# A change to a kernel

A Trainium2 kernel in raw Bass. Each change is traced through the code before it is run; then its result is given, and at the end why.

## The inputs

From the reference program:

~~~python
kernel_name = 'mk_seq_postln_d1_jaxref_r8_1ed4a5'
~~~

The reference program's inputs, by name, type and shape:

~~~text
L0_attn_u: float32 [32, 256, 128]
L0_attn_a_params: float32 [64]
L0_attn_B_w: float32 [128, 128]
L0_attn_C_w: float32 [128, 128]
L0_attn_D: float32 [128]
L0_ffn_router_w: float32 [128, 8]
L0_ffn_router_b: float32 [8]
L0_ffn_sw1: float32 [128, 256]
L0_ffn_sb1: float32 [256]
L0_ffn_sw2: float32 [256, 128]
L0_ffn_sb2: float32 [128]
L0_ffn_rw1: float32 [8, 128, 256]
L0_ffn_rb1: float32 [8, 256]
L0_ffn_rw2: float32 [8, 256, 128]
L0_ffn_rb2: float32 [8, 128]
~~~

## The kernel

This version passes the check below. Parts that the changes do not touch are left out, as marked.

~~~python
from contextlib import ExitStack
import numpy as np
import concourse.bass as bass
from concourse import mybir
F32 = mybir.dt.float32
BF16 = mybir.dt.bfloat16
I32 = mybir.dt.int32
U32 = mybir.dt.uint32
ALU = mybir.AluOpType
ACT = mybir.ActivationFunctionType
AX = mybir.AxisListType.X
P = 128
SEQ = 256
NSEQ = 32
T = NSEQ * SEQ
GT = 512
NG = T // GT
TPG = GT // P
SPG = GT // SEQ
NT = T // P
E = 8
HB = 2
HID = HB * P
PT = 2 * TPG
NP = NG // 2
PAIRS = [(a, b) for a in range(E) for b in range(a + 1, E)]
NB = len(PAIRS)
BLK = 128
NBLK = (T + NB * (BLK - 1)) // BLK
CAP = T + BLK
NULL = NB * CAP
ROW = 260
X_AT, S_AT, P_AT, I_AT = 0, P, 2 * P, 2 * P + 2
WROW = HID + HB
M9 = E + 1
EPS = 1e-5
TAB = 10 + 8 * 5
LAG = 6
DW, DZ, BATCH = 8, 16, 4
SMALL, BIG = 9, 2 + 2 * E + 2 * PT
def shape_constants():
    n = np.arange(P)
    p = np.arange(P)
    k = np.where(p <= 64, p, p - 64)
    im = p > 64
    edge = (p == 0) | (p == 64)
    ang = 2 * np.pi * np.outer(n, k) / P
    cos, sin = np.cos(ang), np.sin(ang)
    sin[:, edge] = 0
    to_basis = np.where(im, -sin, cos)
    to_turned = np.where(im, -cos, -sin)
    to_turned[:, edge] = 0
    m = np.where(edge, 1.0, 2.0)
    from_basis = np.where(im, -sin, cos) * m / P
    from_turned = np.where(im, -cos, -sin) * m / P
    from_turned[:, edge] = 0
    omega = np.zeros((P, P))
    omega[:63] = -2 * np.sin(2 * np.pi * np.outer(np.arange(1, 64), k) / P)
    omega[:, edge] = 0
    key = 2.0 ** (E - 1 - np.arange(E))
    codes = np.array([key[a] + key[b] for a, b in PAIRS])
    words = np.array([a * E + b for a, b in PAIRS])
    start = np.arange(NB) * CAP
    step = np.zeros((P, 3))
    step[:NB, 0] = start
    step[:NB, 1] = np.append(np.diff(words), 0)
    upto = np.zeros((P, NB))
    upto[:NB] = np.triu(np.ones((NB, NB)))
    blocks = np.tile(np.arange(NBLK), (P, 1))
    null = np.full((P, 1), NULL * 64 + words[-1])
    parts = {"ident": np.eye(P), "omega": omega, "to_basis": to_basis, "to_turned": to_turned,
             "from_basis": from_basis, "from_turned": from_turned,
             "before": np.triu(np.ones((P, P)), 1),
             "key": np.tile(key, (P, 1)), "codes": np.tile(codes, (P, 1)), "start": np.tile(start, (P, 1)),
             "step": step, "upto": upto, "blocks": blocks, "first": blocks * 64 * BLK + words[0], "null": null}
    where, at = {}, 0
    for name, part in parts.items():
        where[name] = (at, at + part.shape[1])
        at += part.shape[1]
    consts = np.concatenate(list(parts.values()), axis=1).astype(np.float32)
    pads = np.zeros((BLK, ROW), np.float32)
    pads[:, I_AT] = np.full(BLK, T, np.int32).view(np.float32)
    return consts, pads, where
def build(nc, consts, pads, u, a_params, B_w, C_w, D, router_w, router_b, sw1, sb1, sw2, sb2, rw1, rb1, rw2, rb2, out):
    where = shape_constants()[2]
    NCONST = where["null"][1]
    x_d = u.rearrange("b s d -> (b s) d").rearrange("(g t p) d -> g p t d", p=P, t=TPG)
    out_d = out.rearrange("b s d -> (b s) d")
    rows_d = nc.dram_tensor("slot_rows", (NULL + BLK + 1, ROW), F32).ap()
    pairs_d = nc.dram_tensor("pair_weights", (E * E, P, 2, WROW), F32).ap()
    with ExitStack() as ctx:
        def sb(name, shape, dt=F32):
            return ctx.enter_context(nc.sbuf_tensor(name, shape, dt))
        def sem(name):
            return ctx.enter_context(nc.semaphore(name))
        def sems(name, n):
            return [sem(f"{name}{i}") for i in range(n)]
        bank = [ctx.enter_context(nc.psum_tensor(f"bank{i}", [P, 512], F32)) for i in range(8)]
        ps_xT, ps_x1T, ps_b1, ps_b2, ps_r, ps_misc, ps_sh, ps_sy = bank
        ps_lg = ps_misc[:, 0:PT * E]
        ps_rank = ps_misc[:, PT * E:PT * E + (PT + 1) * NB]
        ps_w9T = ps_misc[0:PT * M9, PT * E + (PT + 1) * NB:PT * E + (PT + 1) * NB + P]
        ps_t, ps_h, ps_y = bank[0:2], (bank[2:4], bank[4:6]), bank[6:8]
        cst = sb("cst", [P, NCONST])
        def const(name):
            return cst[:, where[name][0]:where[name][1]]
        ident = const("ident")
# ... lines 108 to 123 left out
        before = sb("before", [P, P], BF16)
# ... lines 125 to 138 left out
        pay = sb("pay", [P, NT, ROW])
# ... lines 140 to 160 left out
        chosen = [sb(f"chosen{i}", [P, PT + 1, NB], BF16) for i in range(2)]
        rank = sb("rank", [P, PT, NB])
        hrank = sb("hrank", [P, PT, NB])
        carry = sb("carry", [P, 2, NB])
        slots = sb("slots", [P, PT])
        sidx = sb("sidx", [P, NT], U32)
        bt = sb("bt", [NB, 6])
        bti = sb("bti", [NB, 2], I32)
        bcmp = sb("bcmp", [NB, NBLK])
        bword = sb("bword", [1, NBLK])
        btab = sb("btab", [1, NBLK], I32)
        pad_at = sb("pad_at", [1, NB], I32)
        wb = [sb(f"wb{i}", [P, 2, WROW]) for i in range(DW)]
        xt = [sb(f"xt{i}", [P, P]) for i in range(2)]
        hid = [sb(f"hid{i}", [P, 2, HB, P]) for i in range(2)]
# ... lines 176 to 180 left out
        small_in, w_in, null_in = sem("small_in"), sem("w_in"), sem("null_in")
        set_pe, set_act, set_dve, set_pool, tab = (sem(n) for n in ("set_pe", "set_act", "set_dve", "set_pool", "tab"))
        x_in = sems("x_in", 4)
        xT_ps, uT_sb, b_ps, z_sb, run_sb, rot_sb, r_ps = (
            sem(n) for n in ("xT_ps", "uT_sb", "b_ps", "z_sb", "run_sb", "rot_sb", "r_ps"))
        stats, aggr, mv_sb, pow_sb, rstd_sb, x1_sb, x1T_ps, x1T_sb = (
            sem(n) for n in ("stats", "aggr", "mv_sb", "pow_sb", "rstd_sb", "x1_sb", "x1T_ps", "x1T_sb"))
        lg_ps, lg_sb, lgs_sb, ex_sb, route, bins_sb, w9_sb, w9T_ps, w9T_sb, meta_sb = (
            sem(n) for n in ("lg_ps", "lg_sb", "lgs_sb", "ex_sb", "route", "bins_sb", "w9_sb", "w9T_ps", "w9T_sb", "meta_sb"))
        rank_ps, rank_sb, hrank_sb, slots_sb, slot_sb = (
            sem(n) for n in ("rank_ps", "rank_sb", "hrank_sb", "slots_sb", "slot_sb"))
        sh_ps, sh_sb, sy_ps, xs_sb, scattered = (sem(n) for n in ("sh_ps", "sh_sb", "sy_ps", "xs_sb", "scattered"))
        pad_sb, table, tab_pe, tab_sb, tab_step, pads_in = (
            sem(n) for n in ("pad_sb", "table", "tab_pe", "tab_sb", "tab_step", "pads_in"))
        xs_in, wb_in, pair_in = sems("xs_in", DW), sems("wb_in", DW), sem("pair_in")
        xsT_ps, xt_sb, h_ps, h_sb, y_ps, z1_sb, y_sb, st_sb, ag_sb, mvb_sb, rstdb_sb, yo_sb = (
            sem(n) for n in ("xsT_ps", "xt_sb", "h_ps", "h_sb", "y_ps", "z1_sb", "y_sb", "st_sb", "ag_sb", "mvb_sb",
                             "rstdb_sb", "yo_sb"))
        y_out = sems("y_out", DZ)
        block = ctx.enter_context(nc.Block())
        def group(i, lag):
            return i - lag if 0 <= i - lag < NG else None
        def reused(eng, s, count):
            if count > 0:
                eng.wait_ge(s, count)
        STEPS = range(-1, NG + LAG + 1)
        def row(n):
            return pay[:, n % NT, :]
        def word(eng, n):
            return eng.value_load(btab[0:1, n:n + 1], min_val=0, max_val=NULL * 64 + 63)
        @block.sync
        def _(sp):
            small = [(cst[:, :], consts), (bw[:, :], B_w), (cw[:, :], C_w),
                     (apar[:, :], a_params.rearrange("(p o) -> p o", o=1)),
                     (dcol[:, :], D.rearrange("(p o) -> p o", o=1)),
                     (rw[:, :], router_w), (rbias[:, :], router_b.partition_broadcast(P)),
# ... lines 217 to 219 left out
            def load(g):
                reused(sp, xT_ps, g - 3)
                sp.dma_start(xg[g % 4][:, :, :], x_d[g]).then_inc(x_in[g % 4], 16)
            for dst, src in small:
                sp.dma_start(dst, src).then_inc(small_in, 16)
            for g in range(4):
                load(g)
# ... lines 227 to 231 left out
            for dst, src in big:
                sp.dma_start(dst, src).then_inc(w_in, 16)
            sp.wait_ge(set_pool, 1)
            for t in range(PT):
                sp.dma_start(rb9[t * M9:t * M9 + E, t, :], rb2).then_inc(w_in, 16)
                sp.dma_start(rb9[t * M9 + E:(t + 1) * M9, t, :], sb2.rearrange("(o d) -> o d", o=1)).then_inc(w_in, 16)
            sp.dma_start(rows_d[NULL:NULL + BLK, :], pads).then_inc(null_in, 16)
            sp.wait_ge(w_in, BIG * 16)
            sp.wait_ge(set_act, 4)
            for g in range(4, NG):
                load(g)
                a = g - 4
                if a < E - 1:
                    mine = pairs_d[a * E + a + 1:(a + 1) * E].rearrange("n p k c -> p n k c")
                    sp.dma_start(mine[:, :, 0, :], wall[:, a:a + 1, :].to_broadcast([P, E - 1 - a, WROW])).then_inc(pair_in, 16)
                    sp.dma_start(mine[:, :, 1, :], wall[:, a + 1:E, :]).then_inc(pair_in, 16)
            sp.wait_ge(pad_sb, 1)
            for e in range(NB // 2):
                at = sp.value_load(pad_at[0:1, e:e + 1], min_val=e * CAP, max_val=(e + 1) * CAP - BLK)
                sp.dma_start(rows_d[bass.ds(at, BLK), :], pads).then_inc(pads_in, 16)
            def fetch_weights(n, at):
                reused(sp, h_sb, 2 * (n - DW + 1))
                sp.dma_start(wb[n % DW][:, :, :], pairs_d[bass.ds(at & (E * E - 1), 1)]
                             .rearrange("o p k c -> (o p) k c")).then_inc(wb_in[n % DW], 16)
            def fetch_rows(n, at):
                if n >= NT:
                    sp.wait_ge(y_out[(n - NT) % DZ], ((n - NT) // DZ + 1) * 16)
                sp.dma_start(row(n), rows_d[bass.ds(at >> 6, BLK), :]).then_inc(xs_in[n % DW], 16)
            sp.wait_ge(table, 1)
            sp.wait_ge(pair_in, 2 * (E - 1) * 16)
            for n in range(DW):
                fetch_weights(n, word(sp, n))
            sp.wait_ge(scattered, NT * 16)
            sp.wait_ge(pads_in, NB * 16)
            sp.wait_ge(null_in, 16)
            for n in range(DW):
                fetch_rows(n, word(sp, n))
            for n in range(DW, NBLK):
                at = word(sp, n)
                fetch_weights(n, at)
                fetch_rows(n, at)
            for q in range(DZ):
                sp.wait_ge(y_out[q], len(range(q, NBLK, DZ)) * 16)
        @block.tensor
        def _(pe):
            mm = pe.matmul
            pe.wait_ge(small_in, SMALL * 16)
            mm(ps_b1[:, 0:1], const("omega")[0:63, :], apar[0:63, :], start=True, stop=True).then_inc(set_pe, 1)
            mm(ps_b2[:, 0:P], bw[:, :], const("to_basis"), start=True, stop=True)
            mm(ps_b2[:, P:2 * P], bw[:, :], const("to_turned"), start=True, stop=True)
            pe.transpose(ps_b2[:, 2 * P:3 * P], cw[:, :], ident).then_inc(set_pe, 1)
            pe.wait_ge(set_act, 1)
            mm(ps_x1T[:, 0:P], const("from_basis"), cwT[:, :], start=True, stop=True)
            mm(ps_x1T[:, P:2 * P], const("from_turned"), cwT[:, :], start=True, stop=True).then_inc(set_pe, 1)
            pe.transpose(ps_misc[:, 0:(E + 1) * HB], b1r[:, :], ident[0:(E + 1) * HB, 0:(E + 1) * HB]).then_inc(set_pe, 1)
            def inputs(g):
                pe.wait_ge(x_in[g % 4], g // 4 * 16 + 16)
                reused(pe, uT_sb, g)
                for t in range(TPG):
                    last = pe.transpose(ps_xT[:, t * P:(t + 1) * P], xg[g % 4][:, t, :], ident)
                last.then_inc(xT_ps, 1)
            def to_state(g):
                pe.wait_ge(uT_sb, g + 1)
                if g == 0:
                    pe.wait_ge(set_act, 2)
                    pe.wait_ge(tab, 2)
                reused(pe, z_sb, g)
                mm(ps_b1[:, :], g1T[:, :], uT[g % 2][:, :], start=True, stop=True)
                mm(ps_b2[:, :], g2T[:, :], uT[g % 2][:, :], start=True, stop=True).then_inc(b_ps, 1)
            def from_state(g):
                pe.wait_ge(rot_sb, g + 1)
                if g == 0:
                    pe.wait_ge(set_act, 3)
                    pe.wait_ge(set_dve, 1)
                reused(pe, x1_sb, g)
                for t in range(TPG):
                    c = slice(t * P, (t + 1) * P)
                    mm(ps_r[:, c], hc[g % 2][:, c], m1T[:, :], start=True, stop=False)
                    mm(ps_r[:, c], hs[g % 2][:, c], m2T[:, :], start=False, stop=False)
                    last = mm(ps_r[:, c], uT[g % 2][:, c], skip[:, :], start=False, stop=True)
                last.then_inc(r_ps, 1)
            def turned_rows(g):
                pe.wait_ge(x1_sb, g + 1)
                if g == 0:
                    pe.wait_ge(set_act, 3)
                reused(pe, x1T_sb, g)
                for t in range(TPG):
                    last = pe.transpose(ps_x1T[:, t * P:(t + 1) * P], pay[:, g * TPG + t, X_AT:X_AT + P], ident)
                last.then_inc(x1T_ps, 1)
            def logits(g):
                pe.wait_ge(x1T_sb, g + 1)
                if g == 0:
                    pe.wait_ge(set_act, 4)
                if g % 2 == 0:
                    reused(pe, lg_sb, g // 2)
                else:
                    reused(pe, w9T_sb, g // 2)
                for t in range(TPG):
                    at = (g % 2 * TPG + t) * E
                    last = mm(ps_lg[:, at:at + E], x1T[:, (g * TPG + t) * P:(g * TPG + t + 1) * P], rw[:, :],
                              start=True, stop=True)
                last.then_inc(lg_ps, 1)
            def ranks(j):
                pe.wait_ge(bins_sb, j + 1)
                c = chosen[j % 2]
                mm(ps_rank, before[:, :], c[:, :, :].rearrange("p t e -> p (t e)"), start=True, stop=False)
                for t in range(PT):
                    last = mm(ps_rank[:, (t + 1) * NB:(PT + 1) * NB].rearrange("p (t e) -> p t e", e=NB), allones[:, :],
                              c[:, t, :].unsqueeze(1).to_broadcast([P, PT - t, NB]), start=False, stop=t == PT - 1)
                last.then_inc(rank_ps, 1)
            def turned_weights(j):
                pe.wait_ge(w9_sb, j + 1)
                pe.wait_ge(rank_sb, j + 1)
                pe.transpose(ps_w9T, w9[:, :, :].rearrange("p t e -> p (t e)"), ident).then_inc(w9T_ps, 1)
            def shared_first(v):
                if v == 0:
                    pe.wait_ge(w_in, BIG * 16)
                reused(pe, sh_sb, v)
                for b in range(HB):
                    last = mm(ps_sh[:, b * 2 * P:(b + 1) * 2 * P], s1[:, b * P:(b + 1) * P], x1T[:, v * 2 * P:(v + 1) * 2 * P],
                              start=True, stop=True)
                last.then_inc(sh_ps, 1)
            def shared_second(v):
                g, j = v // 2, v // 4
                pe.wait_ge(sh_sb, v + 1)
                pe.wait_ge(w9T_sb, j + 1)
                if v % 2 == 0:
                    reused(pe, xs_sb, g)
                for t in range(2):
                    o = ps_sy[:, (v % 2 * 2 + t) * P:(v % 2 * 2 + t + 1) * P]
                    for b in range(HB):
                        mm(o, hsb[v % 2][:, b, t * P:(t + 1) * P], s2[:, b, :], start=b == 0, stop=False)
                    last = mm(o, w9T[j % 2][:, :], rb9[:, v % 4 * 2 + t, :], start=False, stop=True)
                last.then_inc(sy_ps, 1)
            for i in STEPS:
                s = group(i, LAG)
                if group(i, 0) is not None:
                    to_state(i)
                if s is not None:
                    shared_first(2 * s)
                if group(i, 1) is not None:
                    from_state(i - 1)
                if group(i, -1) is not None:
                    inputs(i + 1)
                if s is not None:
                    if s % 2 == 0:
                        turned_weights(s // 2)
                    if s == NG - 1:
                        pe.transpose(ps_xT[0:NB, 0:P], carry[:, NP % 2, :], ident).then_inc(tab_pe, 1)
                    shared_first(2 * s + 1)
                    if s == NG - 1:
                        pe.wait_ge(tab_sb, 1)
                        mm(ps_xT[0:NB, P:P + 1], const("upto")[0:NB, :], bt[:, 1:2], start=True, stop=True).then_inc(tab_pe, 1)
                    shared_second(2 * s)
                    if s == NG - 1:
                        pe.wait_ge(tab_sb, 2)
                        mm(ps_xT[0:1, 2 * P:2 * P + NBLK], bt[:, 3:4], bcmp[:, :], start=True, stop=True).then_inc(tab_pe, 1)
                if group(i, 3) is not None:
                    logits(i - 3)
                if i % 2 and group(i, 5) is not None:
                    ranks((i - 5) // 2)
                if s is not None:
                    shared_second(2 * s + 1)
                if group(i, 2) is not None:
                    turned_rows(i - 2)
            pe.wait_ge(z_sb, NG)
            pe.wait_ge(x1_sb, NG)
            pe.wait_ge(x1T_sb, NG)
            pe.wait_ge(sh_sb, 2 * NG)
            pe.wait_ge(xs_sb, NG)
            pe.wait_ge(table, 1)
            def turn(n):
                pe.wait_ge(xs_in[n % DW], n // DW * 16 + 16)
                reused(pe, xt_sb, n - 1)
                pe.transpose(ps_t[n % 2][:, 0:P], row(n)[:, X_AT:X_AT + P], ident).then_inc(xsT_ps, 1)
            def first_layer(n):
                v = n % 2
                pe.wait_ge(wb_in[n % DW], (n // DW + 1) * 16)
                pe.wait_ge(xt_sb, n + 1)
                reused(pe, h_sb, 2 * (n - 1))
                for k in range(2):
                    for b in range(HB):
                        last = mm(ps_h[v][k][:, b * P:(b + 1) * P], wb[n % DW][:, k, b * P:(b + 1) * P], xt[v][:, :], start=True, stop=True)
                    last.then_inc(h_ps, 1)
            def second_layer(n, experts):
                v = n % 2
                reused(pe, y_sb, n - 1)
                for k in range(2):
                    pe.wait_ge(h_sb, 2 * n + k + 1)
                    for b in range(HB):
                        w = w2all[:, bass.ds(experts[k], 1), b, :].rearrange("p o d -> p (o d)")
                        last = mm(ps_y[v][:, k * P:(k + 1) * P], hid[v][:, k, b, :], w, start=b == 0, stop=b == HB - 1)
                last.then_inc(y_ps, 1)
# ... lines 425 to 436 left out
        def _(pool):
            pool.memset(rb9[:, :, :], 0.0).then_inc(set_pool, 1)
            pool.memset(half[:, :], -0.5)
            pool.iota(pay[:, :, I_AT:I_AT + 1].bitcast(I32), pattern=[[P, NT], [1, 1]], base=0,
                      channel_multiplier=1).then_inc(set_pool, 1)
            pool.memset(pay[:, :, I_AT + 1:ROW], 0.0).then_inc(set_pool, 1)
            def inverse_root(g):
                v = g % 2
                pool.wait_ge(mv_sb, g + 1)
                reused(pool, x1_sb, g - 1)
                if g == 0:
                    pool.wait_ge(set_pool, 3)
                pool.tensor_tensor(rstd[v][:, :], ve[v][:, :], half[:, :], ALU.pow).then_inc(pow_sb, 1)
                pool.wait_ge(pow_sb, g + 1)
                pool.tensor_tensor(nbias[v][:, :], nm[v][:, :], rstd[v][:, :], ALU.mult).then_inc(rstd_sb, 1)
            def scatter(g):
                pool.wait_ge(slot_sb, g // 2 + 1)
                pool.wait_ge(meta_sb, g // 2 + 1)
                pool.wait_ge(xs_sb, g + 1)
                for t in range(g * TPG, (g + 1) * TPG):
                    pool.indirect_dma_start(rows_d, bass.IndirectOffsetOnAxis(ap=sidx[:, t:t + 1], axis=0),
                                            pay[:, t, :], None).then_inc(scattered, 16)
            for i in STEPS:
                if group(i, LAG + 1) is not None:
                    scatter(i - LAG - 1)
                if group(i, 1) is not None:
                    inverse_root(i - 1)
            def inverse_roots(m):
                pool.wait_ge(mvb_sb, m + 1)
                reused(pool, yo_sb, BATCH * (m - 3))
                k = min(BATCH, NBLK - BATCH * m)
                pool.tensor_tensor(rstdb[m % 4][:, 0:k], veb[m % 2][:, 0:k], half[:, 0:k], ALU.pow).then_inc(rstdb_sb, 1)
            def put(n):
                pool.wait_ge(yo_sb, n + 1)
                pool.indirect_dma_start(out_d, bass.IndirectOffsetOnAxis(ap=row(n)[:, I_AT:I_AT + 1].bitcast(U32), axis=0),
                                        z[n % DZ], None, bounds_check=T - 1, oob_is_err=False).then_inc(y_out[n % DZ], 16)
            inverse_roots(0)
            for n in range(NBLK):
                put(n)
                if n % BATCH == BATCH - 2 and n + 2 < NBLK:
                    inverse_roots(n // BATCH + 1)
        @block.scalar
        def _(act):
# ... lines 480 to 489 left out
            def input_columns(g):
                act.wait_ge(xT_ps, g + 1)
                reused(act, r_ps, g - 1)
                act.copy(uT[g % 2][:, :], ps_xT[:, :]).then_inc(uT_sb, 1)
            def row_columns(g):
                act.wait_ge(x1T_ps, g + 1)
                act.copy(x1T[:, g * GT:(g + 1) * GT], ps_x1T[:, :]).then_inc(x1T_sb, 1)
            def normalise(g):
                act.wait_ge(rstd_sb, g + 1)
                for t in range(TPG):
                    last = act.activation(pay[:, g * TPG + t, X_AT:X_AT + P], ps_r[:, t * P:(t + 1) * P], ACT.Identity,
                                          bias=nbias[g % 2][:, t:t + 1], scale=rstd[g % 2][:, t:t + 1])
                last.then_inc(x1_sb, 1)
            def shared_hidden(v):
                act.wait_ge(sh_ps, v + 1)
                reused(act, sy_ps, v - 1)
                for b in range(HB):
                    last = act.activation(hsb[v % 2][:, b, :], ps_sh[:, b * 2 * P:(b + 1) * 2 * P], ACT.Gelu, bias=sb1c[:, b:b + 1])
                last.then_inc(sh_sb, 1)
            def weight_columns(j):
                act.wait_ge(w9T_ps, j + 1)
                reused(act, sy_ps, 4 * (j - 1))
                act.copy(w9T[j % 2][:, :], ps_w9T).then_inc(w9T_sb, 1)
            def exponents(j):
                act.wait_ge(lgs_sb, j + 1)
                reused(act, meta_sb, j)
                act.activation(ex[:, :, :], lgx[:, :, :], ACT.Exp).then_inc(ex_sb, 1)
            def pad(first, last):
                act.wait_ge(pad_sb, 1)
                for e in range(first, last):
                    at = act.value_load(pad_at[0:1, e:e + 1], min_val=e * CAP, max_val=(e + 1) * CAP - BLK)
                    act.dma_start(rows_d[bass.ds(at, BLK), :], pads).then_inc(pads_in, 16)
            for i in STEPS:
                s = group(i, LAG)
                if s is not None:
                    shared_hidden(2 * s)
                if i % 2 and group(i, 5) is not None:
                    exponents((i - 5) // 2)
                if group(i, -1) is not None:
                    input_columns(i + 1)
                if s is not None:
                    if s % 2 == 0:
                        weight_columns(s // 2)
                    shared_hidden(2 * s + 1)
                    if s >= NG - 2:
                        pad(NB // 2 + 4 * (s - NG + 2), NB // 2 + 4 * (s - NG + 3))
                if group(i, 1) is not None:
                    normalise(i - 1)
                if group(i, 2) is not None:
                    row_columns(i - 2)
            pad(NB // 2 + 8, NB)
            def columns(n):
                act.wait_ge(xsT_ps, n + 1)
                reused(act, h_ps, 2 * (n - 1))
                act.copy(xt[n % 2][:, :], ps_t[n % 2][:, 0:P]).then_inc(xt_sb, 1)
            def hidden(n):
                v = n % 2
                reused(act, y_ps, n - 1)
                for k in range(2):
                    act.wait_ge(h_ps, 2 * n + k + 1)
                    for b in range(HB):
                        last = act.activation(hid[v][:, k, b, :], ps_h[v][k][:, b * P:(b + 1) * P], ACT.Gelu,
                                              bias=wb[n % DW][:, k, HID + b:HID + b + 1])
                    last.then_inc(h_sb, 1)
            columns(0)
            for n in range(NBLK):
                if n + 1 < NBLK:
                    columns(n + 1)
                hidden(n)
        @block.vector
        def _(dve):
            TT = dve.tensor_tensor
            def linker(s, inc=1):
                n = [0]
                def link(ins):
                    n[0] += inc
                    ins.then_inc(s, inc)
                    dve.wait_ge(s, n[0])
                return link, n
            link, links = linker(tab)
            dve.wait_ge(small_in, SMALL * 16)
            link(dve.tensor_scalar(lam[:, 7:8], dcol[:, :], 1.0, None, ALU.add))
            dve.tensor_scalar(skip[:, :], ident, lam[:, 7:8], None, ALU.mult)
            dve.tensor_copy(before[:, :], const("before"))
# ... lines 574 to 577 left out
            dve.memset(w9[:, :, E], 1.0)
            dve.tensor_copy(carry[:, 0, :], const("start")).then_inc(set_dve, 1)
            dve.wait_ge(set_pe, 1)
            link(dve.tensor_copy(lam[:, 2:3], ps_b1[:, 0:1]))
# ... lines 582 to 610 left out
            def seqs(a):
                return a.rearrange("p (s t) -> p s t", s=SPG)
            def in_turns(*chains):
                chains = list(chains)
                while chains:
                    for c in list(chains):
                        if next(c, chains) is chains:
                            chains.remove(c)
            def rotated(g):
                dve.wait_ge(b_ps, g + 1)
                TT(seqs(z1), seqs(ps_b1[:, :]), cos2, ALU.mult)
                yield
                TT(seqs(z2), seqs(ps_b2[:, :]), sin2, ALU.mult).then_inc(z_sb, 1)
                yield
                dve.wait_ge(z_sb, g + 1)
                for q in range(SPG):
                    c = slice(q * SEQ, (q + 1) * SEQ)
                    last = dve.tensor_tensor_scan(run[:, c], z1[:, c], z2[:, c], 0.0, op0=ALU.add, op1=ALU.add)
                last.then_inc(run_sb, 1)
                yield
                dve.wait_ge(run_sb, g + 1)
                reused(dve, r_ps, g - 1)
                TT(seqs(hc[g % 2][:, :]), seqs(run), cos2, ALU.mult)
                yield
                TT(seqs(hs[g % 2][:, :]), seqs(run), sin2, ALU.mult).then_inc(rot_sb, 1)
                yield
            def moments(g):
                v = g % 2
                dve.wait_ge(r_ps, g + 1)
                for t in range(TPG):
                    last = dve.bn_stats(st[v][:, t, :], ps_r[:, t * P:(t + 1) * P])
                last.then_inc(stats, 1)
                yield
                dve.wait_ge(stats, g + 1)
                for t in range(TPG):
                    last = dve.bn_aggr(mv[v][:, t, :], st[v][:, t, :])
                last.then_inc(aggr, 1)
                yield
                dve.wait_ge(aggr, g + 1)
                reused(dve, rstd_sb, g - 1)
                dve.tensor_scalar(ve[v][:, :], mv[v][:, :, 1], EPS, None, ALU.add)
                dve.tensor_scalar(nm[v][:, :], mv[v][:, :, 0], -1.0, None, ALU.mult).then_inc(mv_sb, 1)
                yield
            routed = [0]
            def chained(ins):
                routed[0] += 1
                ins.then_inc(route, 1)
                return routed[0]
            keys = const("key").unsqueeze(1).to_broadcast(per_e)
            codes = const("codes").unsqueeze(1).to_broadcast(per_bin)
            def over_e(a):
                return a.unsqueeze(2).to_broadcast(per_e)
            def choose(j):
                lgs = lgx[:, :, 0:E]
                dve.wait_ge(lg_ps, 2 * j + 2)
                TT(lg[:, :, :], ps_lg.rearrange("p (t e) -> p t e", e=E), rbias[:, :].unsqueeze(1).to_broadcast(per_e),
                   ALU.add).then_inc(lg_sb, 1)
                yield
                dve.wait_ge(lg_sb, j + 1)
# ... lines 670 to 710 left out
            def weigh(j):
                dve.wait_ge(ex_sb, j + 1)
                k = chained(dve.reduce_sum(rc[:, 4, :], ex[:, :, 0:E], AX))
                yield
                dve.wait_ge(route, k)
                k = chained(dve.reciprocal(rc[:, 5, :], rc[:, 4, :]))
                yield
                dve.wait_ge(route, k)
                k = chained(TT(w12[:, :, :], ex[:, :, E:E + 2], rc[:, 5, :].unsqueeze(2).to_broadcast([P, PT, 2]), ALU.mult))
                yield
                dve.wait_ge(route, k)
                reused(dve, w9T_ps, j)
                TT(wt[:, 0, :, :], hot[:, 0, :, :], over_e(w12[:, :, 1]), ALU.mult)
                k = chained(TT(wt[:, 1, :, :], hot[:, 1, :, :], over_e(w12[:, :, 0]), ALU.mult))
                yield
                tiles = slice(j * PT, (j + 1) * PT)
                dve.tensor_copy(pay[:, tiles, P_AT], w12[:, :, 1])
                k2 = chained(dve.tensor_copy(pay[:, tiles, P_AT + 1], w12[:, :, 0]))
                yield
                dve.wait_ge(route, k)
                TT(w9[:, :, 0:E], wt[:, 0, :, :], wt[:, 1, :, :], ALU.add).then_inc(w9_sb, 1)
                yield
                dve.wait_ge(route, k2)
                dve.copy_predicated(pay[:, tiles, P_AT], swap[:, :], w12[:, :, 0])
                dve.copy_predicated(pay[:, tiles, P_AT + 1], swap[:, :], w12[:, :, 1]).then_inc(meta_sb, 1)
                yield
            def slotted(j):
                dve.wait_ge(rank_ps, j + 1)
                ps = ps_rank.rearrange("p (t e) -> p t e", e=NB)
                TT(rank[:, :, :], ps[:, 0:PT, :], carry[:, j % 2, :].unsqueeze(1).to_broadcast(per_bin), ALU.add)
                yield
                TT(carry[:, 1 - j % 2, :], ps[:, PT, :], carry[:, j % 2, :], ALU.add).then_inc(rank_sb, 1)
                yield
                dve.wait_ge(rank_sb, j + 1)
                if j == NP - 1:
                    dve.tensor_copy(pad_at[:, :], carry[0:1, NP % 2, :]).then_inc(pad_sb, 1)
                TT(hrank[:, :, :], chosen[j % 2][:, 0:PT, :], rank[:, :, :], ALU.mult).then_inc(hrank_sb, 1)
                yield
                dve.wait_ge(hrank_sb, j + 1)
                dve.reduce_sum(slots[:, :], hrank[:, :, :], AX).then_inc(slots_sb, 1)
                yield
                dve.wait_ge(slots_sb, j + 1)
                dve.tensor_copy(sidx[:, j * PT:(j + 1) * PT], slots[:, :]).then_inc(slot_sb, 1)
                yield
            def summed(g):
                dve.wait_ge(sy_ps, 2 * g + 2)
                tiles = slice(g * TPG, (g + 1) * TPG)
                TT(pay[:, tiles, S_AT:S_AT + P], ps_sy[:, :].rearrange("p (t d) -> p t d", d=P), pay[:, tiles, X_AT:X_AT + P],
                   ALU.add).then_inc(xs_sb, 1)
                yield
            def block_table():
                tlink, _ = linker(tab_step)
                cnt, nb, upto, v1 = (bt[:, k:k + 1] for k in range(4))
                stp = const("step")[0:NB, :]
                dve.wait_ge(tab_pe, 1)
                tlink(TT(cnt, ps_xT[0:NB, 0:1], stp[:, 0:1], ALU.subtract))
                tlink(dve.tensor_scalar(bti[:, 0:1], cnt, float(BLK - 1), None, ALU.add))
                tlink(dve.tensor_scalar(bti[:, 1:2], bti[:, 0:1], 7, None, ALU.logical_shift_right))
                dve.tensor_copy(nb, bti[:, 1:2]).then_inc(tab_sb, 1)
                dve.wait_ge(tab_sb, 1)
                tlink(dve.tensor_scalar(bt[:, 4:5], nb, -64.0 * BLK, 64.0 * CAP, ALU.mult, ALU.add))
                tlink(TT(v1, bt[:, 4:5], stp[:, 1:2], ALU.add))
                dve.wait_ge(tab_pe, 2)
                tlink(dve.tensor_copy(upto, ps_xT[0:NB, P:P + 1]))
                dve.tensor_scalar(bcmp[:, :], const("blocks")[0:NB, :], upto, None, ALU.is_ge).then_inc(tab_sb, 1)
                dve.wait_ge(tab_pe, 3)
                tlink(TT(bword[:, :], ps_xT[0:1, 2 * P:2 * P + NBLK], const("first")[0:1, :], ALU.add))
                dve.tensor_scalar(btab[:, :], bword[:, :], const("null")[0:1, :], None, ALU.min).then_inc(table, 1)
            pair = [iter(())]
            def some(chain, n):
                for _ in range(n):
                    if next(chain, chain) is chain:
                        return
                    yield
            for i in STEPS:
                if i % 2 == 0 and group(i, 4) is not None:
                    first = []
                    if group(i, 0) is not None:
                        first.append(rotated(i))
# ... lines 790 to 793 left out
                    if group(i, LAG) is not None:
                        later.append(slotted((i - LAG) // 2))
                    in_turns(*later)
                    pair[0] = choose((i - 4) // 2)
                    in_turns(some(pair[0], 4))
                elif i % 2 and group(i, 5) is not None:
                    chains = [pair[0]]
                    if group(i, 0) is not None:
                        chains.append(rotated(i))
                    in_turns(*chains)
                    later = [weigh((i - 5) // 2)]
                    if group(i, 1) is not None:
                        later.append(moments(i - 1))
                    in_turns(*later)
                else:
                    if group(i, 0) is not None:
                        in_turns(rotated(i))
                    later = []
                    if group(i, 1) is not None:
                        later.append(moments(i - 1))
                    if i % 2 == 0 and group(i, LAG) is not None:
                        later.append(slotted((i - LAG) // 2))
                    in_turns(*later)
                if group(i, LAG) is not None:
                    if i - LAG == NG - 1:
                        block_table()
                    in_turns(summed(i - LAG))
            def mix(n):
                v, x, o = n % 2, row(n), z[n % DZ]
                if n >= DZ:
                    dve.wait_ge(y_out[n % DZ], n // DZ * 16)
                dve.wait_ge(y_ps, n + 1)
                dve.scalar_tensor_tensor(out=o, in0=ps_y[v][:, 0:P], scalar=x[:, P_AT:P_AT + 1], in1=x[:, S_AT:S_AT + P],
                                         op0=ALU.mult, op1=ALU.add).then_inc(z1_sb, 1)
                yield
                dve.wait_ge(z1_sb, n + 1)
                dve.scalar_tensor_tensor(out=o, in0=ps_y[v][:, P:2 * P], scalar=x[:, P_AT + 1:P_AT + 2], in1=o,
                                         op0=ALU.mult, op1=ALU.add).then_inc(y_sb, 1)
                yield
            def stats_of(n):
# ... lines 834 to 841 left out
                if k == BATCH - 1 or n == NBLK - 1:
                    dve.wait_ge(ag_sb, n + 1)
                    reused(dve, rstdb_sb, m - 1)
                    dve.tensor_scalar(veb[m % 2][:, 0:k + 1], mvb[m % 4][:, 0:k + 1, 1], EPS, None, ALU.add).then_inc(mvb_sb, 1)
                    yield
            def normalise_out(n):
                m, k = n // BATCH, n % BATCH
                dve.wait_ge(rstdb_sb, m + 1)
                dve.tensor_scalar(z[n % DZ], z[n % DZ], mvb[m % 4][:, k, 0:1], rstdb[m % 4][:, k:k + 1],
                                  ALU.subtract, ALU.mult).then_inc(yo_sb, 1)
                yield
            for n in range(1, NBLK + 2):
# ... lines 854 to 863 left out
_INS = ['L0_attn_u', 'L0_attn_a_params', 'L0_attn_B_w', 'L0_attn_C_w', 'L0_attn_D', 'L0_ffn_router_w', 'L0_ffn_router_b',
        'L0_ffn_sw1', 'L0_ffn_sb1', 'L0_ffn_sw2', 'L0_ffn_sb2', 'L0_ffn_rw1', 'L0_ffn_rb1', 'L0_ffn_rw2', 'L0_ffn_rb2']
_OUTS = [((NSEQ, SEQ, P), 'float32')]
def kernel(**inputs):
# ... lines 868 to 873 left out
    consts, pads, _ = shape_constants()
    for name, a in [("consts", consts), ("pads", pads)] + [(n, inputs[n]) for n in _INS]:
        a = _np.ascontiguousarray(a)
        arrays[f"in_{name}_dram"] = a
        args.append(nc.dram_tensor(f"in_{name}_dram", a.shape, _mybir.dt.from_np(a.dtype), kind="ExternalInput").ap())
    for i, (shape, dtype) in enumerate(_OUTS):
        dt = _mybir.dt.from_np(_np.dtype(dtype))
        args.append(nc.dram_tensor(f"out_{i}_dram", shape, dt, kind="ExternalOutput").ap())
# ... lines 882 to 886 left out
~~~

## The check

Each version is built for the chip and then run in the instruction-level simulator with its race detector on. The run must end, and the outputs must be finite and agree with the reference within bounds. A version can fail by a data race, a semaphore race, a deadlock, NaN or inf, wrong values, a read of memory that it has not written, or a refusal by the build. The simulator fills memory that was never written with NaN and refuses most reads of bytes that still belong to an earlier tile. The race detector takes semaphore waits and drains, with what follows from them, as order. Queue order serves between TensorE's matmuls and transposes, except in the row-tile case below; on another engine it does not order a compute instruction's write after an earlier compute instruction's read, whatever the distance. It also counts as data races, when nothing orders them, two engines on one PSUM bank and 32-partition quadrant, reads included; two matmuls from different row tiles of one tiling mode into one bank and quadrant; and two Pool instructions in which different Q7 cores both read or both write the same 16 partitions, the cores being counted from each operand's start partition. A wait on an engine's compute instruction covers its earlier compute instructions. Most reads of SBUF or PSUM bytes last written under another tensor's name are refused, padding included.

## Change 1, to the kernel above

~~~diff
--- before.py
+++ after.py
@@ -29,6 +29,7 @@
 NBLK = (T + NB * (BLK - 1)) // BLK
 CAP = T + BLK
 NULL = NB * CAP
+EARLY = ((NP - 1) * PT * P - NB * (BLK - 1) + BLK - 1) // BLK
 ROW = 260
 X_AT, S_AT, P_AT, I_AT = 0, P, 2 * P, 2 * P + 2
 WROW = HID + HB
@@ -37,6 +38,7 @@
 TAB = 10 + 8 * 5
 LAG = 6
 DW, DZ, BATCH = 8, 16, 4
+SP_PADS = (EARLY - DW + 1) // 2
 SMALL, BIG = 9, 2 + 2 * E + 2 * PT
 def shape_constants():
     n = np.arange(P)
@@ -61,18 +63,19 @@
     codes = np.array([key[a] + key[b] for a, b in PAIRS])
     words = np.array([a * E + b for a, b in PAIRS])
     start = np.arange(NB) * CAP
+    null = NULL // BLK * E * E + words[-1]
+    over = null + E * E * NBLK
     step = np.zeros((P, 3))
     step[:NB, 0] = start
-    step[:NB, 1] = np.append(np.diff(words), 0)
+    step[:NB, 1] = over - start // BLK * E * E - words
     upto = np.zeros((P, NB))
     upto[:NB] = np.triu(np.ones((NB, NB)))
     blocks = np.tile(np.arange(NBLK), (P, 1))
-    null = np.full((P, 1), NULL * 64 + words[-1])
     parts = {"ident": np.eye(P), "omega": omega, "to_basis": to_basis, "to_turned": to_turned,
              "from_basis": from_basis, "from_turned": from_turned,
              "before": np.triu(np.ones((P, P)), 1),
              "key": np.tile(key, (P, 1)), "codes": np.tile(codes, (P, 1)), "start": np.tile(start, (P, 1)),
-             "step": step, "upto": upto, "blocks": blocks, "first": blocks * 64 * BLK + words[0], "null": null}
+             "step": step, "upto": upto, "blocks": blocks, "first": over + blocks * E * E, "null": np.full((P, 1), null)}
     where, at = {}, 0
     for name, part in parts.items():
         where[name] = (at, at + part.shape[1])
@@ -86,7 +89,8 @@
     NCONST = where["null"][1]
     x_d = u.rearrange("b s d -> (b s) d").rearrange("(g t p) d -> g p t d", p=P, t=TPG)
     out_d = out.rearrange("b s d -> (b s) d")
-    rows_d = nc.dram_tensor("slot_rows", (NULL + BLK + 1, ROW), F32).ap()
+    rows_d = nc.dram_tensor("slot_rows", (NULL + 2 * BLK, ROW), F32).ap()
+    blocks_d = rows_d.rearrange("(n p) c -> n p c", p=BLK)
     pairs_d = nc.dram_tensor("pair_weights", (E * E, P, 2, WROW), F32).ap()
     with ExitStack() as ctx:
         def sb(name, shape, dt=F32):
@@ -164,9 +168,9 @@
         carry = sb("carry", [P, 2, NB])
         slots = sb("slots", [P, PT])
         sidx = sb("sidx", [P, NT], U32)
-        bt = sb("bt", [NB, 6])
+        bt = sb("bt", [NB, 10])
         bti = sb("bti", [NB, 2], I32)
-        bcmp = sb("bcmp", [NB, NBLK])
+        bcmp = sb("bcmp", [NB, 2, NBLK])
         bword = sb("bword", [1, NBLK])
         btab = sb("btab", [1, NBLK], I32)
         pad_at = sb("pad_at", [1, NB], I32)
@@ -189,7 +193,8 @@
             sem(n) for n in ("lg_ps", "lg_sb", "lgs_sb", "ex_sb", "route", "bins_sb", "w9_sb", "w9T_ps", "w9T_sb", "meta_sb"))
         rank_ps, rank_sb, hrank_sb, slots_sb, slot_sb = (
             sem(n) for n in ("rank_ps", "rank_sb", "hrank_sb", "slots_sb", "slot_sb"))
-        sh_ps, sh_sb, sy_ps, xs_sb, scattered = (sem(n) for n in ("sh_ps", "sh_sb", "sy_ps", "xs_sb", "scattered"))
+        sh_ps, sh_sb, sy_ps, xs_sb, scattered, scattered_last = (
+            sem(n) for n in ("sh_ps", "sh_sb", "sy_ps", "xs_sb", "scattered", "scattered_last"))
         pad_sb, table, tab_pe, tab_sb, tab_step, pads_in = (
             sem(n) for n in ("pad_sb", "table", "tab_pe", "tab_sb", "tab_step", "pads_in"))
         xs_in, wb_in, pair_in = sems("xs_in", DW), sems("wb_in", DW), sem("pair_in")
@@ -207,7 +212,7 @@
         def row(n):
             return pay[:, n % NT, :]
         def word(eng, n):
-            return eng.value_load(btab[0:1, n:n + 1], min_val=0, max_val=NULL * 64 + 63)
+            return eng.value_load(btab[0:1, n:n + 1], min_val=0, max_val=NULL // BLK * E * E + E * E - 1)
         @block.sync
         def _(sp):
             small = [(cst[:, :], consts), (bw[:, :], B_w), (cw[:, :], C_w),
@@ -245,10 +250,6 @@
                     mine = pairs_d[a * E + a + 1:(a + 1) * E].rearrange("n p k c -> p n k c")
                     sp.dma_start(mine[:, :, 0, :], wall[:, a:a + 1, :].to_broadcast([P, E - 1 - a, WROW])).then_inc(pair_in, 16)
                     sp.dma_start(mine[:, :, 1, :], wall[:, a + 1:E, :]).then_inc(pair_in, 16)
-            sp.wait_ge(pad_sb, 1)
-            for e in range(NB // 2):
-                at = sp.value_load(pad_at[0:1, e:e + 1], min_val=e * CAP, max_val=(e + 1) * CAP - BLK)
-                sp.dma_start(rows_d[bass.ds(at, BLK), :], pads).then_inc(pads_in, 16)
             def fetch_weights(n, at):
                 reused(sp, h_sb, 2 * (n - DW + 1))
                 sp.dma_start(wb[n % DW][:, :, :], pairs_d[bass.ds(at & (E * E - 1), 1)]
@@ -256,20 +257,28 @@
             def fetch_rows(n, at):
                 if n >= NT:
                     sp.wait_ge(y_out[(n - NT) % DZ], ((n - NT) // DZ + 1) * 16)
-                sp.dma_start(row(n), rows_d[bass.ds(at >> 6, BLK), :]).then_inc(xs_in[n % DW], 16)
+                sp.dma_start(row(n), blocks_d[bass.ds(at >> 6, 1)].rearrange("o p c -> (o p) c")).then_inc(xs_in[n % DW], 16)
+            def pad(e):
+                sp.wait_ge(pad_sb, 1)
+                at = sp.value_load(pad_at[0:1, e:e + 1], min_val=e * CAP, max_val=(e + 1) * CAP - BLK)
+                sp.dma_start(rows_d[bass.ds(at, BLK), :], pads).then_inc(pads_in, 16)
             sp.wait_ge(table, 1)
             sp.wait_ge(pair_in, 2 * (E - 1) * 16)
-            for n in range(DW):
+            for n in range(2):
                 fetch_weights(n, word(sp, n))
-            sp.wait_ge(scattered, NT * 16)
-            sp.wait_ge(pads_in, NB * 16)
-            sp.wait_ge(null_in, 16)
-            for n in range(DW):
-                fetch_rows(n, word(sp, n))
-            for n in range(DW, NBLK):
+            sp.wait_ge(scattered, (NT - PT) * 16)
+            for n in range(NBLK):
+                if n == EARLY:
+                    sp.wait_ge(table, 2)
+                    sp.wait_ge(scattered_last, PT * 16)
+                    sp.wait_ge(pads_in, NB * 16)
+                    sp.wait_ge(null_in, 16)
                 at = word(sp, n)
-                fetch_weights(n, at)
+                if n >= 2:
+                    fetch_weights(n, at)
                 fetch_rows(n, at)
+                if DW <= n < EARLY and n % 2 == 0:
+                    pad((n - DW) // 2)
             for q in range(DZ):
                 sp.wait_ge(y_out[q], len(range(q, NBLK, DZ)) * 16)
         @block.tensor
@@ -363,8 +372,19 @@
                         mm(o, hsb[v % 2][:, b, t * P:(t + 1) * P], s2[:, b, :], start=b == 0, stop=False)
                     last = mm(o, w9T[j % 2][:, :], rb9[:, v % 4 * 2 + t, :], start=False, stop=True)
                 last.then_inc(sy_ps, 1)
+            def counts(k):
+                pe.wait_ge(rank_sb, NP - 1 + k)
+                pe.transpose(ps_xT[0:NB, 0:P], carry[:, (NP - 1 + k) % 2, :], ident).then_inc(tab_pe, 1)
+            def sums(k):
+                pe.wait_ge(tab_sb, 2 * k + 1)
+                mm(ps_xT[0:NB, P:P + 1], const("upto")[0:NB, :], bt[:, 1:2], start=True, stop=True).then_inc(tab_pe, 1)
+            def words(k):
+                pe.wait_ge(tab_sb, 2 * k + 2)
+                n = EARLY if k == 0 else NBLK - EARLY
+                mm(ps_xT[0:1, 2 * P:2 * P + n], bt[:, 5:6], bcmp[:, 1, 0:n], start=True, stop=True).then_inc(tab_pe, 1)
             for i in STEPS:
                 s = group(i, LAG)
+                table_of = {NG - 3: 0, NG - 2: 1}.get(s)
                 if group(i, 0) is not None:
                     to_state(i)
                 if s is not None:
@@ -376,16 +396,14 @@
                 if s is not None:
                     if s % 2 == 0:
                         turned_weights(s // 2)
-                    if s == NG - 1:
-                        pe.transpose(ps_xT[0:NB, 0:P], carry[:, NP % 2, :], ident).then_inc(tab_pe, 1)
+                    if table_of is not None:
+                        counts(table_of)
                     shared_first(2 * s + 1)
-                    if s == NG - 1:
-                        pe.wait_ge(tab_sb, 1)
-                        mm(ps_xT[0:NB, P:P + 1], const("upto")[0:NB, :], bt[:, 1:2], start=True, stop=True).then_inc(tab_pe, 1)
+                    if table_of is not None:
+                        sums(table_of)
                     shared_second(2 * s)
-                    if s == NG - 1:
-                        pe.wait_ge(tab_sb, 2)
-                        mm(ps_xT[0:1, 2 * P:2 * P + NBLK], bt[:, 3:4], bcmp[:, :], start=True, stop=True).then_inc(tab_pe, 1)
+                    if table_of is not None:
+                        words(table_of)
                 if group(i, 3) is not None:
                     logits(i - 3)
                 if i % 2 and group(i, 5) is not None:
@@ -399,7 +417,7 @@
             pe.wait_ge(x1T_sb, NG)
             pe.wait_ge(sh_sb, 2 * NG)
             pe.wait_ge(xs_sb, NG)
-            pe.wait_ge(table, 1)
+            pe.wait_ge(table, 2)
             def turn(n):
                 pe.wait_ge(xs_in[n % DW], n // DW * 16 + 16)
                 reused(pe, xt_sb, n - 1)
@@ -455,7 +473,7 @@
                 pool.wait_ge(xs_sb, g + 1)
                 for t in range(g * TPG, (g + 1) * TPG):
                     pool.indirect_dma_start(rows_d, bass.IndirectOffsetOnAxis(ap=sidx[:, t:t + 1], axis=0),
-                                            pay[:, t, :], None).then_inc(scattered, 16)
+                                            pay[:, t, :], None).then_inc(scattered if g < NG - 2 else scattered_last, 16)
             for i in STEPS:
                 if group(i, LAG + 1) is not None:
                     scatter(i - LAG - 1)
@@ -514,11 +532,10 @@
                 act.wait_ge(lgs_sb, j + 1)
                 reused(act, meta_sb, j)
                 act.activation(ex[:, :, :], lgx[:, :, :], ACT.Exp).then_inc(ex_sb, 1)
-            def pad(first, last):
+            def pad(e):
                 act.wait_ge(pad_sb, 1)
-                for e in range(first, last):
-                    at = act.value_load(pad_at[0:1, e:e + 1], min_val=e * CAP, max_val=(e + 1) * CAP - BLK)
-                    act.dma_start(rows_d[bass.ds(at, BLK), :], pads).then_inc(pads_in, 16)
+                at = act.value_load(pad_at[0:1, e:e + 1], min_val=e * CAP, max_val=(e + 1) * CAP - BLK)
+                act.dma_start(rows_d[bass.ds(at, BLK), :], pads).then_inc(pads_in, 16)
             for i in STEPS:
                 s = group(i, LAG)
                 if s is not None:
@@ -532,12 +549,12 @@
                         weight_columns(s // 2)
                     shared_hidden(2 * s + 1)
                     if s >= NG - 2:
-                        pad(NB // 2 + 4 * (s - NG + 2), NB // 2 + 4 * (s - NG + 3))
+                        for e in range(4):
+                            pad(SP_PADS + 4 * (s - NG + 2) + e)
                 if group(i, 1) is not None:
                     normalise(i - 1)
                 if group(i, 2) is not None:
                     row_columns(i - 2)
-            pad(NB // 2 + 8, NB)
             def columns(n):
                 act.wait_ge(xsT_ps, n + 1)
                 reused(act, h_ps, 2 * (n - 1))
@@ -556,6 +573,8 @@
                 if n + 1 < NBLK:
                     columns(n + 1)
                 hidden(n)
+                if n % 2 == 0 and SP_PADS + 8 + n // 2 < NB:
+                    pad(SP_PADS + 8 + n // 2)
         @block.vector
         def _(dve):
             TT = dve.tensor_tensor
@@ -758,24 +777,51 @@
                 TT(pay[:, tiles, S_AT:S_AT + P], ps_sy[:, :].rearrange("p (t d) -> p t d", d=P), pay[:, tiles, X_AT:X_AT + P],
                    ALU.add).then_inc(xs_sb, 1)
                 yield
-            def block_table():
-                tlink, _ = linker(tab_step)
-                cnt, nb, upto, v1 = (bt[:, k:k + 1] for k in range(4))
+            tlink, _ = linker(tab_step)
+            def block_table(k):
+                cnt, nb, upto, before_, taken, nval = (bt[:, c:c + 1] for c in range(6))
+                nall, room = bt[:, 6:7], bt[:, 7:8]
                 stp = const("step")[0:NB, :]
-                dve.wait_ge(tab_pe, 1)
+                n = slice(0, EARLY) if k == 0 else slice(0, NBLK - EARLY)
+                dve.wait_ge(tab_pe, 3 * k + 1)
                 tlink(TT(cnt, ps_xT[0:NB, 0:1], stp[:, 0:1], ALU.subtract))
-                tlink(dve.tensor_scalar(bti[:, 0:1], cnt, float(BLK - 1), None, ALU.add))
+                yield
+                tlink(dve.tensor_scalar(bti[:, 0:1], cnt, float(k * (BLK - 1)), None, ALU.add))
+                yield
                 tlink(dve.tensor_scalar(bti[:, 1:2], bti[:, 0:1], 7, None, ALU.logical_shift_right))
-                dve.tensor_copy(nb, bti[:, 1:2]).then_inc(tab_sb, 1)
-                dve.wait_ge(tab_sb, 1)
-                tlink(dve.tensor_scalar(bt[:, 4:5], nb, -64.0 * BLK, 64.0 * CAP, ALU.mult, ALU.add))
-                tlink(TT(v1, bt[:, 4:5], stp[:, 1:2], ALU.add))
-                dve.wait_ge(tab_pe, 2)
+                yield
+                if k == 0:
+                    dve.memset(taken, 0.0)
+                    dve.tensor_copy(nb, bti[:, 1:2]).then_inc(tab_sb, 1)
+                else:
+                    tlink(dve.tensor_copy(nall, bti[:, 1:2]))
+                    yield
+                    TT(nb, nall, taken, ALU.subtract).then_inc(tab_sb, 1)
+                dve.wait_ge(tab_sb, 2 * k + 1)
+                yield
+                dve.wait_ge(tab_pe, 3 * k + 2)
                 tlink(dve.tensor_copy(upto, ps_xT[0:NB, P:P + 1]))
-                dve.tensor_scalar(bcmp[:, :], const("blocks")[0:NB, :], upto, None, ALU.is_ge).then_inc(tab_sb, 1)
-                dve.wait_ge(tab_pe, 3)
-                tlink(TT(bword[:, :], ps_xT[0:1, 2 * P:2 * P + NBLK], const("first")[0:1, :], ALU.add))
-                dve.tensor_scalar(btab[:, :], bword[:, :], const("null")[0:1, :], None, ALU.min).then_inc(table, 1)
+                yield
+                tlink(TT(before_, upto, nb, ALU.subtract))
+                yield
+                tlink(dve.tensor_scalar(bcmp[:, 0, n], const("blocks")[0:NB, n], before_, None, ALU.is_ge))
+                yield
+                tlink(TT(room, before_, taken, ALU.subtract))
+                yield
+                tlink(dve.tensor_scalar(nval, room, float(E * E), stp[:, 1:2], ALU.mult, ALU.add))
+                yield
+                dve.scalar_tensor_tensor(out=bcmp[:, 1, n], in0=const("blocks")[0:NB, n], scalar=upto, in1=bcmp[:, 0, n],
+                                         op0=ALU.is_ge, op1=ALU.subtract).then_inc(tab_sb, 1)
+                if k == 0:
+                    tlink(dve.tensor_scalar(room, before_, -1.0, float(EARLY), ALU.mult, ALU.add))
+                    yield
+                    tlink(dve.tensor_scalar(taken, room, 0.0, nb, ALU.max, ALU.min))
+                    yield
+                dve.wait_ge(tab_pe, 3 * k + 3)
+                at = slice(0, EARLY) if k == 0 else slice(EARLY, NBLK)
+                tlink(TT(bword[:, at], ps_xT[0:1, 2 * P:2 * P + n.stop], const("first")[0:1, n], ALU.add))
+                yield
+                dve.tensor_scalar(btab[:, at], bword[:, at], const("null")[0:1, :], None, ALU.min).then_inc(table, 1)
             pair = [iter(())]
             def some(chain, n):
                 for _ in range(n):
@@ -802,6 +848,8 @@
                         chains.append(rotated(i))
                     in_turns(*chains)
                     later = [weigh((i - 5) // 2)]
+                    if (i - 5) // 2 == NP - 1:
+                        later.append(block_table(0))
                     if group(i, 1) is not None:
                         later.append(moments(i - 1))
                     in_turns(*later)
@@ -815,8 +863,8 @@
                         later.append(slotted((i - LAG) // 2))
                     in_turns(*later)
                 if group(i, LAG) is not None:
-                    if i - LAG == NG - 1:
-                        block_table()
+                    if i - LAG == NG - 2:
+                        in_turns(block_table(1))
                     in_turns(summed(i - LAG))
             def mix(n):
                 v, x, o = n % 2, row(n), z[n % DZ]
~~~

### Trace

1. Hunks in diff order.
- Constants: EARLY and SP_PADS are added. null, over, step column 1 and first are recoded in units of 64 per block.
- DRAM: slot_rows grows to NULL+256 rows, with the view blocks_d.
- SBUF: bt becomes [NB,10] and bcmp [NB,2,NBLK]. Semaphore scattered_last is new, and word's bound changes.
- SP: the early pad block goes. Rows start after 56 scatters, the remaining waits move to n == EARLY, and pads are interleaved.
- PE: counts/sums/words run at s=13 and s=14 into ps_xT, and the later wait is table ≥ 2.
- Pool: the last two groups increment scattered_last.
- ACT: pad(e) is partly moved into the block loop.
- DVE: block_table(k) becomes a generator run twice.

2. Numbers. NG=16, NT=64, PT=8, NP=8, NB=28, CAP=8320=65·128, NULL=232960=1820·128, NBLK=11748//128=91. EARLY=(7168-3556+127)//128=29 and SP_PADS=22//2=11. Are there always 29 full blocks after seven pairs? The floor sum is at least (7168-28·127)/128=28.2, so an integer of at least 29. The total of ceilings is at most 91, which leaves at most 62 for the second table.

3. Word arithmetic. null=116480+55=116535 and over=null+5824=122359. `scalar=upto ... is_ge, subtract` gives -1 exactly for before_ ≤ j < upto. nval=(before_-taken)·64+over-start/128·64-words. Adding first=over+64j to -nval gives 64·(start/128+j-before_+taken)+words. With nb=0 both comparisons agree and the term vanishes. Past the last block, `min` with null applies. The largest true word is 1819·64+55, below null. All values are below 2^24, with one nonzero product per column. For k=1, j is local and first[:,0:62] is local too, while nb=nall-taken; taken=clip(29-before_,0,nb). Consistent.

4. Address bounds: `at >> 6` reaches 1820, and 233216/128=1822 blocks exist. The low six bits still carry the pair, as `at & (E * E - 1)` uses them; PE's decode is left out, but these bits are unchanged.

5. Are early block contents written? Slots are rank plus carry, so after pairs 0..6 each bin's prefix is filled. `scattered if g < NG - 2` gives 14·4=56 increments of 16, and SP waits (64-8)·16, the full sum. scattered_last gets 8·16. No partial count is used.

6. Can the fetch of rows 0..28 touch bytes that the last scatters or pads write? Last-pair slots lie at or above the seven-pair count, pads above the final count, and early blocks below it. The bytes are disjoint. The passing kernel already has pads, the null write and scatters in flight together in slot_rows, so the accesses are told apart by address there. Destination pay tiles 0..28 were scattered already (tiles 0..55 complete), and each scatter followed xs_sb, meta_sb and slot_sb. Remaining DVE and Pool work is on tiles 56..63. At n=29 both scatter sums hold.

7. Pad coverage. SP: even n from 8 to 28, 11 pads, e=0..10. ACT: s=14 gives 11..14 and s=15 gives 15..18; then 19+n//2<28 for n=0..16 gives 19..27. That is 28 in total, matching `NB * 16`. null_in is also waited before the first possible null block.

8. Does the EARLY wait close a cycle? ACT's last pad follows hidden(16). It needs rows and weights through about 17, plus PE lookahead. SP reaches n=28 on h_sb ≥ 42, hence hidden(20), whose inputs are at most a few blocks past 20, against 28 fetched. Exact PE lookahead is left out, but the weight window of 8 is unchanged and rows were already tied to it from n=8. PE's table ≥ 2 does not depend on SP's row loop. Nothing hangs.

9. Table 0 at i=19. DVE finishes choose(7), then runs weigh(7) beside block_table(0). PE: shared_first(26), counts(0) with rank_sb ≥ 7 (slotted(6) at i=18, carry half 1), shared_first(27), sums(0) on tab_sb 1, shared_second(26) needing w9T_sb ≥ 7 and xs_sb ≥ 13, words(0) on tab_sb 2, then ranks(7). ACT runs shared_hidden(26), then exponents(7) after lgs_sb. weigh's ex_sb ≥ 8 needs shared_hidden(26), which follows PE's shared_first(26), choose(7), already issued, and meta_sb 7. No cycle appears.

10. Table 1 at i=20. slotted(7) writes carry half 0 and rank_sb 8; rank_ps 8 came from PE at i=19. counts(1) reads half (8)%2=0. turned_weights(7) precedes it and needs w9_sb 8, from i=19. shared_second(28) needs w9T_sb 8, from ACT's weight_columns(7), before ACT's pads. It also needs xs_sb 14, from summed(13) at i=19. tab_pe then counts 4,5,6 and tab_sb 3,4, as waited.

11. Bank 0. ACT's last ps_xT read is input_columns(15), covered by uT_sb 16 in to_state(15). sums(0) writes after tab_sb 1, hence after the cnt read. words(0) follows tab_sb 2, hence after the upto copy. counts(1) waits for rank_sb 8, incremented after the bword read of table 0 on DVE. PE's final-phase writes wait for table 2. The bank is never shared unordered.

12. DVE read-after-write, which the Trainium skill's VectorE page says the automatic DRAIN after every DVE op does not protect. cnt, bti, nall, upto, before_, bcmp half 0, room, nval, taken and bword all pass through tlink. The memset of taken and the nb copy are covered by the tab_sb 1 wait; in k=1, nb by the tab_sb 3 wait. The one tlink counter is shared across both calls, so its counts continue. Overwrites in k=1: nb after tab_pe 2, bcmp and nval after tab_pe 3, room after tlinks. PE reads carry half 1 and no later code writes it.

13. btab: table 0 writes 0:29 and table 1 writes 29:91. SP reads n<29 after table 1 and n ≥ 29 after table 2. PE waits for table 2. Disjoint where concurrent.

14. Operand legality. The tensor_scalar and scalar_tensor_tensor operands are from partition 0, with at most one PSUM tensor. The matmul is lhsT bt[:,5:6] [28,1], rhs [28,n], out [1,n] in columns 256 to 256+62, inside the bank. SBUF grows by 380 bytes per partition.

15. xs_in and wb_in reuse: n ≥ 8 still follows h_sb ≥ 2(n-7), after PE's wait on slot n-8. The first two weight fetches use distinct semaphores. No mixing.

16. Weighing: no fault was met. The riskiest access is the early fetch of rows from slot_rows while the last eight scatters are in flight. `sp.wait_ge(scattered, (NT - PT) * 16)` with the 29-full-block bound closes it. Residual doubt lies in how concurrent indirect writes are judged and in left-out lines. The forecast is a pass.

Verdict before the run: it passes the check (chance of passing: 87 in 100).

### Result

The version passed the check.

## Why change 1 passed

A near version deadlocked:

~~~text
DeadlockException: Deadlock detected!
simulate(): machine quiescent with 18 timeline(s) still parked — deadlock:
  Core 0: DVE waits for PE, PE waits for DVE.
  Core 0: DVE is stuck at I-11950 (TensorTensor, kernel.py:684): lg_ps (Sem127) is 15 and must be >= 16. PE I-3622 (M
~~~

From that version to this one (the hunks that bear on the fault; 7 others are left out):

~~~diff
--- before.py
+++ after.py
@@ -384,5 +385,5 @@
             for i in STEPS:
                 s = group(i, LAG)
-                table_of = {NG - 4: 0, NG - 2: 1}.get(s)
+                table_of = {NG - 3: 0, NG - 2: 1}.get(s)
                 if group(i, 0) is not None:
                     to_state(i)
@@ -835,4 +849,6 @@
                     in_turns(*chains)
                     later = [weigh((i - 5) // 2)]
+                    if (i - 5) // 2 == NP - 1:
+                        later.append(block_table(0))
                     if group(i, 1) is not None:
                         later.append(moments(i - 1))
@@ -848,6 +864,6 @@
                     in_turns(*later)
                 if group(i, LAG) is not None:
-                    if i - LAG in (NG - 4, NG - 2):
-                        block_table(int(i - LAG == NG - 2))
+                    if i - LAG == NG - 2:
+                        in_turns(block_table(1))
                     in_turns(summed(i - LAG))
             def mix(n):
~~~

The place most likely to break is the first table's position against the router's last pair. `choose(7)` waits for `lg_ps` 16, which comes from `logits(15)`, issued by PE at i=18. With `table_of = {NG - 3: 0, NG - 2: 1}.get(s)`, `sums(0)` and `words(0)` run only at i=19, after `logits(15)`. DVE finishes `choose(7)` at i=19, then runs `later.append(block_table(0))`.

The near version used `NG - 4`, so at i=18 PE met the table before `logits(i - 3)`. On DVE the same i=18 runs `in_turns(some(pair[0], 4))`, which opens `choose(7)`, before the old `block_table(...)` call. DVE therefore waits for `lg_ps` 16 while PE waits for a `tab_sb` increment that only `block_table(0)` gives. The message shows exactly this: DVE stuck with `lg_ps` at 15, needing 16, and PE waiting for DVE. PE's parked instruction is cut off; it is likely `sums(0)` on `tab_sb` 1, since `slotted(6)` had already supplied `rank_sb` 7.

The rule is from the code: each engine takes its waits in program order, so two waits that precede each other's producers form a cycle.

The trace in hindsight. The forecast was right. Step 9 decided it by walking i=19, but it only says "DVE finishes choose(7)" and does not name `logits(15)` at i=18, the line that makes this true. Step 16 ranks the early row fetch as riskiest, whereas the near run shows the table's place to be a real danger. One figure is off: step 3 gives the largest true word as 1819·64+55, but a bin holds at most 8192 rows, so at most 64 blocks, and the last bin ends at block 1755+63=1818. The word is 1818·64+55, still below null, and nothing rests on the difference. Step 8 rested partly on PE's left-out lookahead and steps 4 and 9 touch left-out code. The pass settles, for the checker, the doubt over early row fetches beside the last eight scatters, and that SP's wait at `n == EARLY` closes no cycle. Behaviour on a chip: not run.

To carry over. When a cross-engine exchange is moved into a software-pipelined loop, list for that trip what each engine still issues after its new wait, and check that the partner needs none of it before its answering increment.
